# A change to a kernel

A Trainium2 kernel in raw Bass. Each change is traced through the code before it is run; then its result is given, and at the end why.

## The inputs

From the reference program:

~~~python
kernel_name = 'mk_gnn_ffn_d2_gnn_r8_62f190'
~~~

The reference program's inputs, by name, type and shape:

~~~text
x: float32 [6250, 256]
src: int32 [100000]
dst: int32 [100000]
edge_attr_256: float32 [100000, 256]
L0_gnn_W_f: float32 [256, 128]
L0_gnn_a_src_f: float32 [4, 32]
L0_gnn_a_dst_f: float32 [4, 32]
L0_gnn_b_f: float32 [128]
L0_gnn_W_b: float32 [256, 128]
L0_gnn_a_src_b: float32 [4, 32]
L0_gnn_a_dst_b: float32 [4, 32]
L0_gnn_b_b: float32 [128]
L0_gnn_W_fuse: float32 [256, 256]
L0_gnn_b_fuse: float32 [256]
L0_gnn_gamma: float32 [256]
L0_gnn_beta: float32 [256]
L0_gnn_run_mean: float32 [256]
L0_gnn_run_var: float32 [256]
L0_ffn_Wg: float32 [256, 8]
L0_ffn_bg: float32 [8]
L0_ffn_W1: float32 [8, 256, 512]
L0_ffn_b1: float32 [8, 512]
L0_ffn_W2: float32 [8, 512, 256]
L0_ffn_b2: float32 [8, 256]
L1_gnn_Wq: float32 [256, 256]
L1_gnn_bq: float32 [256]
L1_gnn_Wk: float32 [256, 256]
L1_gnn_bk: float32 [256]
L1_gnn_Wv: float32 [256, 256]
L1_gnn_bv: float32 [256]
L1_gnn_We: float32 [256, 256]
L1_gnn_Ws: float32 [256, 256]
L1_gnn_bs: float32 [256]
L1_ffn_W_fx: float32 [256, 512]
L1_ffn_b_fx: float32 [512]
L1_ffn_W_x: float32 [256, 512]
L1_ffn_b_x: float32 [512]
L1_ffn_W_slice: float32 [64, 64]
L1_ffn_b_slice: float32 [64]
L1_ffn_W_q: float32 [64, 64]
L1_ffn_W_k: float32 [64, 64]
L1_ffn_W_v: float32 [64, 64]
L1_ffn_W_out: float32 [512, 256]
L1_ffn_b_out: float32 [256]
L1_ffn_temperature: float32 [1, 8, 1, 1]
~~~

## The kernel

This version passes the check below. Parts that the changes do not touch are left out, as marked.

~~~python
import concourse.bass as bass
from concourse import mybir
from contextlib import ExitStack
FP32 = mybir.dt.float32
BF16 = mybir.dt.bfloat16
I32 = mybir.dt.int32
ALU = mybir.AluOpType
ACT = mybir.ActivationFunctionType
AX = mybir.AxisListType
P = 128
N, D = 6250, 256
E = 100000
NI = -(-N // P)
NG, GT = 7, 7
assert NG * GT == NI
B = 8
T = 784
# ... lines 18 to 21 left out
H, C = 8, 32
DEN, MX = H * C, H * C + H
SW = H * C + 2 * H
# ... lines 25 to 29 left out
class Chip:
    def semaphores(self, phase, prefix):
        made = []
        def semaphore(name):
# ... lines 34 to 53 left out
    c.nc.vector.tensor_scalar(w["rstd"][:, 0:n], w["mv"][:, 0:n, 1], LN_EPS, None, ALU.add).then_inc(sqrt_in, 1)
# ... lines 55 to 98 left out
def layer0_tables(c):
    nc, A = c.nc, c.A
    with ExitStack() as s:
        sb = lambda n, shape, dt=FP32: s.enter_context(nc.sbuf_tensor(n, shape, dt))
        sem = lambda n: s.enter_context(nc.semaphore(n))
        pb = lambda n: s.enter_context(nc.psum_tensor(n, [P, 512], FP32))
# ... lines 105 to 108 left out
        xln = sb("t_xln", [P, GT, D])
        xT = sb("t_xT", [P, 2, GT * P])
        row = sb("t_row", [P, 2, GT, TW])
        psT = [pb("t_psT0"), pb("t_psT1")]
        psO = [pb("t_psO0"), pb("t_psO1")]
        loaded, zeroed, wt, wtc, wa, ready = (sem("t_" + n) for n in ("ld", "z", "wt", "wtc", "wa", "rdy"))
        vin, root, xr, tr, tc, mm, oc, st = (sem("t_" + n) for n in ("vin", "root", "xr", "tr", "tc", "mm", "oc", "st"))
# ... lines 116 to 203 left out
def sort_edges(c):
    nc, A = c.nc, c.A
    U = 2
    with ExitStack() as s:
        sb = lambda n, shape, dt=FP32: s.enter_context(nc.sbuf_tensor(n, shape, dt))
# ... lines 209 to 220 left out
        with ExitStack() as s1:
            sb1 = lambda n, shape, dt=FP32: s1.enter_context(nc.sbuf_tensor(n, shape, dt))
            sem = c.semaphores(s1, "h_")
            pb = lambda n: s1.enter_context(nc.psum_tensor(n, [P, 512], FP32))
# ... lines 225 to 349 left out
        def rank_pass(k, rec_out, only_if_unsorted):
            with ExitStack() as s2:
                sb2 = lambda n, shape, dt=FP32: s2.enter_context(nc.sbuf_tensor(f"s{k}_{n}", shape, dt))
                sem = c.semaphores(s2, f"s{k}_")
                pb = lambda n, shape=(P, 512), dt=FP32: s2.enter_context(nc.psum_tensor(f"s{k}_{n}", list(shape), dt))
# ... lines 355 to 363 left out
                psT = [pb(f"psT{u}", (P, 1024), BF16) for u in range(U)]
# ... lines 365 to 486 left out
def targets_logits(c):
    nc = c.nc
    with ExitStack() as s:
        sb = lambda n, shape, dt=FP32: s.enter_context(nc.sbuf_tensor(n, shape, dt))
        sem = c.semaphores(s, "a_")
# ... lines 492 to 494 left out
        rows = sb("a_rows", [P, 2, GT, 4])
        val = sb("a_val", [P, 2, T, 4])
        first = sb("a_first", [P, 2, TW])
        ld, rl, sc, fg, vl, chunk = (sem(n) for n in ("ld", "rl", "sc", "fg", "vl", "chunk"))
# ... lines 499 to 510 left out
        def _(pool):
            pool.wait_ge(ld, 64)
            pool.wait_ge(rl, 32)
            with pool.Fori(0, NG) as g:
# ... lines 515 to 517 left out
                for j in range(GT):
                    for d, st in enumerate((c.st_f, c.st_b)):
                        pool.indirect_dma_start(st, bass.IndirectOffsetOnAxis(ap=idx[:, d, j:j + 1], axis=0),
                                                rows[:, d, j, :], None).then_inc(sc, 16)
                pool.wait_ge(sc, (g + 1) * (2 * GT * 16))
                c.alone(pool)
            for d, (tab, col) in enumerate(((c.t1, 0), (c.t2, 1))):
                pool.indirect_dma_start(first[:, d, :], None, tab,
                                        bass.IndirectOffsetOnAxis(ap=c.rec[:, d, 0, col:col + 1], axis=0)).then_inc(fg, 16)
# ... lines 527 to 545 left out
def order_attributes(c):
    nc, A = c.nc, c.A
    U = 2
    with ExitStack() as s:
        sb = lambda n, shape, dt=FP32: s.enter_context(nc.sbuf_tensor("o_" + n, shape, dt))
        sem = c.semaphores(s, "o_")
        idx, rows = sb("idx", [P, U, B, 4], I32), sb("rows", [P, U, B, D])
        staged, so0, so1, g0, g1, free = (sem(n) for n in ("staged", "so0", "so1", "g0", "g1", "free"))
# ... lines 554 to 556 left out
        def _(pool):
            with pool.If(c.flag_on(pool) > 0):
                with pool.Fori(0, NBLK // U) as i:
                    for u in range(U):
                        pool.wait_ge(free, i * U + u + 1)
                        c.alone(pool)
                        nc.gpsimd.tensor_copy(idx[:, u], c.rec[:, 0, bass.ds((i * U + u) * B, B), :]).then_inc(staged, 1)
                        pool.wait_ge(staged, i * U + u + 1)
                        c.alone(pool)
                        for j in range(B):
                            pool.indirect_dma_start(rows[:, u, j, :], None, A["edge_attr_256"],
                                                    bass.IndirectOffsetOnAxis(ap=idx[:, u, j, 2:3], axis=0)).then_inc(got[u], 16)
        @block.sync
        def _(sp):
            with sp.If(c.flag_on(sp) > 0):
                sp.sem_inc(free, U)
                with sp.Fori(0, NBLK // U) as i:
                    for u in range(U):
                        sp.wait_ge(got[u], (i + 1) * (16 * B))
                        sp.dma_start(c.ea_sorted.rearrange("(p t) w -> p (t w)", p=P)[:, bass.ds((i * U + u) * (B * D), B * D)],
                                     rows[:, u, :, :]).then_inc(so[u], 16)
                        sp.wait_ge(so[u], (i + 1) * 16)
                        sp.sem_inc(free, 1)
def edge_pass(c, layer):
# ... lines 581 to 584 left out
    with ExitStack() as s:
        sb = lambda n, shape, dt=FP32: s.enter_context(nc.sbuf_tensor(f"e{layer}_{n}", shape, dt))
        sem = c.semaphores(s, f"e{layer}_")
        pb = lambda n: s.enter_context(nc.psum_tensor(f"e{layer}_{n}", [P, 512], FP32))
# ... lines 589 to 591 left out
        else:
# ... lines 593 to 595 left out
            psT = [pb(f"psT{n}") for n in range(4)]
# ... lines 597 to 600 left out
        ex = sb("ex", [P, 2, H, B])
# ... lines 602 to 605 left out
        st = sb("st", [P, U, B, SW])
        ld, gat0, gat1, eg0, eg1, used, exd, cwd, dnd, std, act_st, so0, so1, free, dump, tp, tcp, ep, ed = (
            sem(n) for n in ("ld", "gat0", "gat1", "eg0", "eg1", "used", "exd", "cwd", "dnd", "std", "acts", "so0",
                             "so1", "free", "dump", "tp", "tcp", "ep", "ed"))
        gat, eg, so = [gat0, gat1], [eg0, eg1], [so0, so1]
        q_used = sem("q_used")
        staged, fxd, act_mt = sem("staged"), sem("fxd"), sem("act_mt")
# ... lines 613 to 615 left out
        def _(sp):
# ... lines 617 to 619 left out
            sp.dma_start(state[EP:EP + 1, :], st[0:1, 1, B - 1, :]).then_inc(so[1], 16)
            sp.wait_ge(so[1], 16)
            sp.sem_inc(free, 1)
            unsorted = c.flag_on(sp) if layer == 1 else None
            def load_attributes(b, u):
                at_ = bass.ds(b * (B * D), B * D)
                rows = lambda a: a.rearrange("(p t) w -> p (t w)", t=T)[:, at_]
                with sp.If(unsorted > 0):
                    sp.dma_start(ea[0:112, u, :, :], rows(c.ea_sorted[0:112 * T, :])).then_inc(eg[u], 16)
                    sp.dma_start(ea[112:P, u, :, :], rows(c.ea_sorted[112 * T:EP, :])).then_inc(eg[u], 16)
                with sp.Else():
                    sp.dma_start(ea[0:112, u, :, :], rows(A["edge_attr_256"][0:112 * T, :])).then_inc(eg[u], 16)
                    sp.dma_start(ea[112:P, u, :, :], rows(c.ea_tail)).then_inc(eg[u], 16)
            def store(i, u):
                blk = i * U + u
                sp.wait_ge(act_st, blk + 2)
                sp.dma_start(state[0:EP, :].rearrange("(p t) w -> p (t w)", p=P)[:, bass.ds(blk * (B * SW), B * SW)],
                             st[:, u, :, :]).then_inc(so[u], 16)
                sp.wait_ge(so[1 - u], (i + 1) * 16)
                sp.sem_inc(free, 1)
# ... lines 640 to 653 left out
        def _(pool):
            pool.sem_inc(used, U)
            pool.sem_inc(q_used, U)
# ... lines 657 to 681 left out
        def _(v):
# ... lines 683 to 691 left out
            if layer == 1:
                v.sem_inc(ed, 4)
            with v.Fori(0, NBLK // U) as i:
                for u in range(U):
# ... lines 696 to 723 left out
                    flat = lambda a: a.rearrange("p h b -> p (h b)")
# ... lines 725 to 730 left out
                    tt(ex[:, 0, :, :], ex[:, 0, :, :], mt[:, :, 1:B1], ALU.subtract).then_inc(exd, 1)
# ... lines 732 to 734 left out
                    wt = lambda h0, n: cw[:, 1, h0:h0 + n, 1:B1].rearrange("p h b -> p b h").unsqueeze(3).to_broadcast([P, B, n, C])
# ... lines 736 to 755 left out
        def _(act):
            act.sem_inc(act_st, 1)
            def transposed_attributes(blk):
                if layer == 1:
                    for m in range(4):
                        act.wait_ge(tp, blk * 4 + m + 1)
                        nc.scalar.activation(eaT[:, m, :, :, :].rearrange("p a b c -> p (a b c)"), psT[m][:, :],
                                             ACT.Copy).then_inc(tcp, 1)
            def one_block(blk, u, ahead):
                if ahead:
                    transposed_attributes(blk + 1)
                act.wait_ge(exd, blk + 1)
                nc.scalar.activation(cw[:, :, :, 1:B1].rearrange("p x h b -> p (x h) b"),
                                     ex[:].rearrange("p x h b -> p (x h) b"), ACT.Exp).then_inc(cwd, 1)
                act.wait_ge(cwd, blk + 1)
                nc.scalar.activation(fx[:].rearrange("p (h k) b -> p h k b", k=C),
                                     cw[:, 0, :, :].unsqueeze(2).to_broadcast([P, H, C, B1]), ACT.Copy).then_inc(fxd, 1)
# ... lines 773 to 775 left out
                nc.scalar.activation(st[:, u, :, DEN:MX].rearrange("p b h -> p h b"), den[:, :, 1:B1],
                                     ACT.Copy).then_inc(act_mt, 1)
                act.wait_ge(std, blk + 1)
                nc.scalar.activation(wv[:, :, 0], wv[:, :, B], ACT.Copy)
                nc.scalar.activation(st[:, u, :, 0:D], wv[:, :, 1:B1].rearrange("p n b -> p b n"),
                                     ACT.Copy).then_inc(act_st, 1)
# ... lines 782 to 787 left out
        if layer == 1:
            @block.tensor
            def _(pe):
                pe.wait_ge(ld, 16)
                with pe.Fori(0, NBLK // U) as i:
                    for u in range(U):
                        blk = i * U + u
                        pe.wait_ge(eg[u], (i + 1) * 32)
                        def turn(m):
                            for j in range(2):
                                for k in range(2):
                                    o = (2 * j + k) * P
                                    last = nc.tensor.transpose(psT[m][:, o:o + P], ea[:, u, 2 * m + j, k * P:(k + 1) * P],
                                                               c.ident[:])
                            last.then_inc(tp, 1)
# ... lines 803 to 814 left out
def join_tails(c, layer):
# ... lines 816 to 818 left out
    wd = hd * C
    with ExitStack() as s:
        sb = lambda n, shape, dt=FP32: s.enter_context(nc.sbuf_tensor(f"j{layer}_{n}", shape, dt))
        sem = c.semaphores(s, f"j{layer}_")
        pb = lambda n: s.enter_context(nc.psum_tensor(f"j{layer}_{n}", [P, 512], FP32))
        nxt = sb("nxt", [P, nd], I32)
        last, opened, key, first, before = (sb(n, [P, nd]) for n in ("last", "open", "key", "first", "before"))
# ... lines 826 to 833 left out
        nz, nl, kd, kr, mr, xd, fd, sd, gd = (sem(n) for n in ("nz", "nl", "kd", "kr", "mr", "xd", "fd", "sd", "gd"))
# ... lines 835 to 844 left out
        def _(v):
# ... lines 846 to 877 left out
            tt(fac[:], c.tail[:, MX:SW], top[:], ALU.subtract).then_inc(xd, 1)
# ... lines 879 to 896 left out
        def _(act):
            act.wait_ge(xd, 1)
            nc.scalar.activation(fac[:], fac[:], ACT.Exp).then_inc(fd, 1)
# ... lines 900 to 913 left out
def combine(c, layer):
# ... lines 915 to 917 left out
    wd = hd * C
    wc = wd + 2 * hd + 1
    parts = 3 if layer == 0 else 2
    with ExitStack() as s:
        sb = lambda n, shape, dt=FP32: s.enter_context(nc.sbuf_tensor(f"c{layer}_{n}", shape, dt))
        sem = c.semaphores(s, f"c{layer}_")
        pb = lambda n: s.enter_context(nc.psum_tensor(f"c{layer}_{n}", [P, 512], FP32))
# ... lines 925 to 939 left out
        ld, gat, tl, ohd, cm, ccd, xd, fd, used, tr, tc, mm, fs = (sem(n) for n in (
            "ld", "gat", "tl", "ohd", "cm", "ccd", "xd", "fd", "used", "tr", "tc", "mm", "fs"))
        catd = sem("catd")
        if layer == 0:
# ... lines 944 to 946 left out
            psT, psF = [pb("psT0"), pb("psT1")], [pb("psF0"), pb("psF1")]
# ... lines 948 to 950 left out
        def _(sp):
            for d in range(nd):
                sp.dma_start(endn[:, d, :], c.ends[d][1][0:NI * P].rearrange("(p i) -> p i", i=NI)).then_inc(ld, 16)
            if layer == 0:
# ... lines 955 to 959 left out
                with sp.Fori(0, NG) as g:
                    sp.wait_ge(used, g + 1)
                    for d, tab in enumerate((c.t1, c.t2)):
                        sp.dma_start(own[:, d, :, :],
                                     tab.rearrange("(p i) w -> p (i w)", i=NI)[:, bass.ds(g * (GT * TW), GT * TW)]).then_inc(tl, 16)
        @block.gpsimd
        def _(pool):
            pool.wait_ge(ld, nld)
            with pool.Fori(0, NG) as g:
# ... lines 969 to 972 left out
                for d in range(nd):
                    for j in range(GT):
                        pool.indirect_dma_start(r[:, d, j, :], None, c.state[layer],
                                                bass.IndirectOffsetOnAxis(ap=idx[:, d, j:j + 1], axis=0)).then_inc(gat, 16)
        @block.vector
        def _(v):
            tt, ts, copy = nc.vector.tensor_tensor, nc.vector.tensor_scalar, nc.vector.tensor_copy
            v.sem_inc(used, 1)
# ... lines 981 to 995 left out
            with v.Fori(0, NG) as g:
# ... lines 997 to 1060 left out
                flat = lambda a: a.rearrange("p i d -> p (i d)")
                if layer == 0:
                    tt(num[:], num[:], vec[:, 0, :].unsqueeze(1).to_broadcast([P, GT, D]), ALU.add).then_inc(catd, 1)
                    v.sem_inc(used, 1)
                    for j in range(GT):
                        v.wait_ge(mm, g * GT + j + 1)
# ... lines 1067 to 1071 left out
                else:
                    tt(xg, xg, flat(num[:]), ALU.add).then_inc(used, 1)
                v.drain()
        @block.scalar
        def _(act):
            if layer == 0:
                act.wait_ge(xd, 1)
                nc.scalar.activation(vec[:, 3, :], vec[:, 3, :], ACT.Sqrt).then_inc(fd, 1)
            x0 = 1 if layer == 0 else 0
            with act.Fori(0, NG) as g:
                for n in range(nd * GT):
                    act.wait_ge(cm, g * (nd * GT) + n + 1)
                    nc.scalar.activation(cc[:, n // GT, n % GT, :], psC[n % 2][:, 0:wc], ACT.Copy).then_inc(ccd, 1)
                act.wait_ge(xd, g + 1 + x0)
                nc.scalar.activation(xa[:].rearrange("p a b i h -> p (a b i h)"),
                                     xa[:].rearrange("p a b i h -> p (a b i h)"), ACT.Exp).then_inc(fd, 1)
                if layer == 0:
                    for j in range(GT):
                        act.wait_ge(tr, g * GT + j + 1)
                        nc.scalar.activation(cT[:, :, j * P:(j + 1) * P],
                                             psT[j % 2][:, 0:2 * P].rearrange("p (k n) -> p k n", k=2), ACT.Copy).then_inc(tc, 1)
        @block.tensor
        def _(pe):
            pe.wait_ge(ld, nld)
            with pe.Fori(0, NG) as g:
# ... lines 1097 to 1102 left out
                if layer == 0:
                    pe.wait_ge(catd, g + 1)
                    for j in range(GT):
                        if j >= 2:
                            pe.wait_ge(tc, g * GT + j - 1)
                        for k in range(2):
                            last = nc.tensor.transpose(psT[j % 2][:, k * P:(k + 1) * P], num[:, j, k * P:(k + 1) * P], c.ident[:])
                        last.then_inc(tr, 1)
                    for j in range(GT):
                        pe.wait_ge(tc, g * GT + j + 1)
                        if j >= 2:
                            pe.wait_ge(fs, g * GT + j - 1)
                        for k in range(2):
                            last = nc.tensor.matmul(psF[j % 2][:, 0:D], cT[:, k, j * P:(j + 1) * P], wf[:, k, :],
                                                    start=(k == 0), stop=(k == 1))
                        last.then_inc(mm, 1)
                pe.wait_ge(ccd, (g + 1) * (nd * GT))
def normalize_group(c, v, w, xln, g, vin, root, xr):
    layernorm_stats(c, v, w, lambda j: c.x[:, bass.ds((g * GT + j) * D, D)], GT, vin, root, g + 1)
# ... lines 1122 to 1127 stand in the diff
    for j in range(GT):
        act.wait_ge(tr, g * GT + j + 1)
        c.nc.scalar.activation(xT[:, :, j * P:(j + 1) * P], psT[j % 2][:, 0:2 * P].rearrange("p (k n) -> p k n", k=2),
                               ACT.Copy).then_inc(tc, 1)
def transposes(c, pe, xln, g, xr, tr, tc, psT):
    for j in range(GT):
        pe.wait_ge(xr, g * GT + j + 1)
        if j >= 2:
            pe.wait_ge(tc, g * GT + j - 1)
        for k in range(2):
            last = c.nc.tensor.transpose(psT[j % 2][:, k * P:(k + 1) * P], xln[:, j, k * P:(k + 1) * P], c.ident[:])
        last.then_inc(tr, 1)
def experts(c):
    nc, A = c.nc, c.A
# ... lines 1142 to 1146 left out
    with ExitStack() as s:
        sb = lambda n, shape, dt=FP32: s.enter_context(nc.sbuf_tensor("m_" + n, shape, dt))
        sem = c.semaphores(s, "m_")
        pb = lambda n: s.enter_context(nc.psum_tensor("m_" + n, [P, 512], FP32))
# ... lines 1151 to 1153 left out
        w = {"stats": sb("st", [P, GT, 6]), "mv": sb("mv", [P, GT, 2]), "rstd": sb("rs", [P, GT])}
        xln, xT = sb("xln", [P, GT, D]), sb("xT", [P, 2, 2, GT * P])
# ... lines 1156 to 1163 left out
        ld, lw, vin, root, xr, tr, tc, gd, md, mt_, mc, bt, ba, hp, gelud, yd, ya = (sem(n) for n in (
            "ld", "lw", "vin", "root", "xr", "tr", "tc", "gd", "md", "mt", "mc", "bt", "ba", "hp", "gelud", "yd", "ya"))
        block = s.enter_context(nc.Block())
        def all_groups(eng, unit, step):
            def group(g, par, ahead):
                for u in range(UNITS):
                    unit(g, par, u)
                    if ahead and u:
                        step(g + 1, 1 - par, u)
            for n in range(1, UNITS):
                step(0, 0, n)
            with eng.Fori(0, NG // 2) as i:
# ... lines 1176 to 1197 left out
        def _(v):
# ... lines 1199 to 1201 left out
            v.sem_inc(ya, 2)
            def step(g, par, n):
                if n == STATS:
                    for j in range(GT):
                        nc.vector.bn_stats(w["stats"][:, j, :], c.x[:, bass.ds((g * GT + j) * D, D)])
                    v.drain()
                    for j in range(GT):
                        nc.vector.bn_aggr(w["mv"][:, j, :], w["stats"][:, j, :])
                    v.drain()
                    ts(w["rstd"][:], w["mv"][:, :, 1], LN_EPS, None, ALU.add).then_inc(vin, 1)
                elif n == SCALE:
                    v.wait_ge(root, g + 1)
                    nc.vector.reciprocal(w["rstd"][:], w["rstd"][:])
                    v.drain()
                    for j in range(GT):
                        ts(xln[:, j, :], c.x[:, bass.ds((g * GT + j) * D, D)], w["mv"][:, j, 0:1],
                           w["rstd"][:, j:j + 1], ALU.subtract, ALU.mult).then_inc(xr, 1)
                elif n == GATE:
                    v.wait_ge(gd, g + 1)
                    tt(gate[:], psM[0][:, 0:GT * EXP].rearrange("p (i e) -> p i e", e=EXP),
                       bg[:].unsqueeze(1).to_broadcast([P, GT, EXP]), ALU.add)
                    v.drain()
                    gj = gate[:].unsqueeze(2).to_broadcast([P, GT, EXP, EXP])
                    gi = gate[:].unsqueeze(3).to_broadcast([P, GT, EXP, EXP])
                    tt(gt[:], gj, gi, ALU.is_gt)
                    tt(eq[:], gj, gi, ALU.is_equal)
                    v.drain()
                    tt(eq[:], eq[:], lower[:].unsqueeze(1).to_broadcast([P, GT, EXP, EXP]), ALU.mult)
                    v.drain()
                    tt(gt[:], gt[:], eq[:], ALU.add)
                    v.drain()
                    nc.vector.tensor_reduce(rank[:], gt[:], AX.X, ALU.add)
                    v.drain()
                    ts(mask[:, par], rank[:], 1.5, None, ALU.is_lt).then_inc(md, 1)
                elif BIAS <= n < BIAS + 4:
                    for j in pairs[n - BIAS]:
                        v.wait_ge(bt, g * GT + j + 1)
                        xj = c.x[:, bass.ds((g * GT + j) * D, D)]
                        tt(xj, psM[j % 2][:, 0:D], xj, ALU.add).then_inc(ba, 1)
                    v.drain()
# ... lines 1242 to 1253 left out
        def _(act):
            act.wait_ge(ld, 16 * (3 + 3 * EXP))
            def step(g, par, n):
                if n == STATS + 1:
                    act.wait_ge(vin, g + 1)
                    nc.scalar.activation(w["rstd"][:], w["rstd"][:], ACT.Sqrt).then_inc(root, 1)
                elif TURN <= n < TURN + 4:
                    for j in pairs[n - TURN]:
                        act.wait_ge(tr, g * GT + j + 1)
                        nc.scalar.activation(xT[:, par, :, j * P:(j + 1) * P],
                                             psM[j % 2][:, 0:2 * P].rearrange("p (k n) -> p k n", k=2), ACT.Copy).then_inc(tc, 1)
                elif n == MASK:
                    for q, (t0, m) in enumerate(halves):
                        act.wait_ge(mt_, g * 2 + q + 1)
                        nc.scalar.activation(maskT[:, t0 * P:(t0 + m) * P], psM[q][0:EXP, 0:m * P], ACT.Copy).then_inc(mc, 1)
# ... lines 1269 to 1276 left out
        def _(pe):
            mm = nc.tensor.matmul
            pe.wait_ge(ld, 16 * (3 + 3 * EXP))
            pe.sem_inc(gelud, HC)
            def step(g, par, n):
                if TURN <= n < TURN + 4:
                    if n == TURN and not isinstance(g, int):
                        pe.wait_ge(ba, g * GT)
                    for j in pairs[n - TURN]:
                        pe.wait_ge(xr, g * GT + j + 1)
                        if j >= 2:
                            pe.wait_ge(tc, g * GT + j - 1)
                        for k in range(2):
                            last = nc.tensor.transpose(psM[j % 2][:, k * P:(k + 1) * P], xln[:, j, k * P:(k + 1) * P], c.ident[:])
                        last.then_inc(tr, 1)
                elif n == GATE:
                    pe.wait_ge(tc, (g + 1) * GT)
                    for j in range(GT):
                        for k in range(2):
                            last = mm(psM[0][:, j * EXP:(j + 1) * EXP], xT[:, par, k, j * P:(j + 1) * P], wg[:, k, :],
                                      start=(k == 0), stop=(k == 1))
                    last.then_inc(gd, 1)
                elif n == MASK:
                    pe.wait_ge(md, g + 1)
                    for q, (t0, m) in enumerate(halves):
                        for j in range(m):
                            last = nc.tensor.transpose(psM[q][0:EXP, j * P:(j + 1) * P], mask[:, par, t0 + j, :], c.ident[:])
                        last.then_inc(mt_, 1)
                elif BIAS <= n < BIAS + 4:
                    pe.wait_ge(mc, g * 2 + 2)
                    for j in pairs[n - BIAS]:
                        if j >= 2:
                            pe.wait_ge(ba, g * GT + j - 1)
                        mm(psM[j % 2][:, 0:D], maskT[:, j * P:(j + 1) * P], b2[:], start=True, stop=True).then_inc(bt, 1)
            def hidden(g, par, u):
                t0, n = halves[u % 2]
                for k in range(HC):
                    pe.wait_ge(gelud, (g * UNITS + u) * HC + k + 1)
                    for q in range(2):
                        last = mm(psH[k][:, 0:n * P], w1[:, u // 2, q, k * P:(k + 1) * P],
                                  xT[:, par, q, t0 * P:(t0 + n) * P], start=(q == 0), stop=(q == 1))
                    last.then_inc(hp, 1)
            def output(g, u):
                t0, n = halves[u % 2]
                pe.wait_ge(gelud, (g * UNITS + u) * HC + 2 * HC)
                for t in range(t0, t0 + n):
                    y = (u // 2) * GT + t
                    pe.wait_ge(ya, g * (EXP * GT) + y + 1)
                    for k in range(HC):
                        last = mm(psY[y % 2][:, 0:D], hT[:, u % 2, k, (t - t0) * P:(t - t0 + 1) * P], w2[:, u // 2, k, :],
                                  start=(k == 0), stop=(k == HC - 1))
                    last.then_inc(yd, 1)
            def unit(g, par, u):
                hidden(g, par, u)
                if u:
                    output(g, u - 1)
                if u == UNITS - 1:
                    output(g, u)
            all_groups(pe, unit, step)
def layer1_tables(c):
    nc, A = c.nc, c.A
    with ExitStack() as s:
        sb = lambda n, shape, dt=FP32: s.enter_context(nc.sbuf_tensor("q_" + n, shape, dt))
        sem = c.semaphores(s, "q_")
# ... lines 1341 to 1402 stand in the diff
        rl = s.enter_context(nc.semaphore("r_ld"))
        block = s.enter_context(nc.Block())
        @block.sync
        def _(sp):
            sp.dma_start(c.rec[:, 0, :, :], c.rec_d.rearrange("(p t) w -> p t w", p=P)).then_inc(rl, 16)
            sp.wait_ge(rl, 16)
        @block.vector
        def _(v):
            v.wait_ge(rl, 16)
            k = c.rec[:, 0, :, 0]
            nc.vector.memset(c.sep[:, 0, 0:1], 0.0)
            nc.vector.tensor_tensor(c.sep[:, 0, 1:T], k[:, 1:T], k[:, 0:T - 1], ALU.is_equal)
            v.drain()
            nc.vector.tensor_scalar(c.sep[:], c.sep[:], 1.0, BIG, ALU.subtract, ALU.mult)
            v.drain()
SH, SG, SC = 8, 64, 64
SQ = SH * SG // P
def slice_attention(c):
    nc, A = c.nc, c.A
    ones = D
    XW = D + 1
    with ExitStack() as s:
        sb = lambda n, shape, dt=FP32: s.enter_context(nc.sbuf_tensor("f_" + n, shape, dt))
        sem = c.semaphores(s, "f_")
# ... lines 1427 to 1432 left out
        wc, bc = sb("wc", [P, 2, 512]), sb("bc", [P, 512])
        with ExitStack() as s1:
# ... lines 1435 to 1437 left out
            ld, t1, t1c, w1, td = (sem(n) for n in ("ld", "t1", "t1c", "w1", "td"))
            block = s1.enter_context(nc.Block())
            @block.sync
            def _(sp):
# ... lines 1442 to 1448 left out
                with nc.allow_non_contiguous_dma("biases one word per partition"):
# ... lines 1450 to 1456 left out
            def _(pe):
                pe.wait_ge(ld, 192)
                for h in range(SH):
                    for k in range(2):
                        o = ((h % 2) * 2 + k) * P
                        last = nc.tensor.transpose(psA[h // 2][0:SC, o:o + P], wx[:, k, h * SC:(h + 1) * SC], c.ident[:])
# ... lines 1463 to 1471 left out
            def _(act):
                act.wait_ge(t1, 1)
                for q in range(4):
                    last = nc.scalar.activation(wxT[:, 2 * q:2 * q + 2, :, :].rearrange("p a b c -> p (a b c)"),
                                                psA[q][0:SC, :], ACT.Copy)
                last.then_inc(t1c, 1)
            @block.vector
            def _(v):
                tt, ts = nc.vector.tensor_tensor, nc.vector.tensor_scalar
                v.wait_ge(ld, 192)
                ts(temp[:], temp[:], 0.1, 5.0, ALU.max, ALU.min)
                v.drain()
                nc.vector.reciprocal(temp[:], temp[:])
                v.wait_ge(w1, 1)
                v.drain()
                hg = lambda a: a.rearrange("p (h g) -> p h g", g=SG)
                it = temp[:].unsqueeze(2).to_broadcast([P, SH, SG])
                for k in range(2):
                    tt(hg(wc[:, k, :]), hg(psW[k][:, :]), it, ALU.mult)
                tt(hg(bc[:]), hg(psB[:, :]), bsl[:].unsqueeze(1).to_broadcast([P, SH, SG]), ALU.add)
                v.drain()
# ... lines 1493 to 1505 stand in the diff
            psL = [pb2("psL0"), pb2("psL1")]
# ... lines 1507 to 1520 stand in the diff
                               allow_small_or_imprecise_dtypes=True).then_inc(ri, 1)
# ... lines 1522 to 1593 stand in the diff
        ow = sb("ow", [P, SQ, D])
        with ExitStack() as s3:
            sb3 = lambda n, shape, dt=FP32: s3.enter_context(nc.sbuf_tensor("f3_" + n, shape, dt))
            pb3 = lambda n: s3.enter_context(nc.psum_tensor("f3_" + n, [P, 512], FP32))
            sh = sb3("sh", [SG, SH, XW])
            shT = sb3("shT", [P, 2, SH, SG])
            rn, nm = sb3("rn", [SG, SH]), sb3("nm", [SG, SH])
            tok, bt = sb3("tok", [SG, SH, SC]), sb3("bt", [SG, SH, SC])
            tokT, qT, kT = sb3("tokT", [SC, SH, SG]), sb3("qT", [SC, SH, SG]), sb3("kT", [SC, SH, SG])
            vv = sb3("vv", [SG, SH, SC])
            at, atT = sb3("at", [SG, SH, SG]), sb3("atT", [SG, SH, SG])
            mx, dn = sb3("mx", [SG, SH]), sb3("dn", [SG, SH])
            oT = sb3("oT", [SC, SH, SG])
            owh = sb3("owh", [SG, SH, D])
            ps = [pb3(f"ps{n}") for n in range(8)]
            mv, step, back, fin = (sem("3" + n) for n in ("mv", "step", "back", "fin"))
# ... lines 1610 to 1623 left out
            def _(pe):
                mm, turn = nc.tensor.matmul, nc.tensor.transpose
                pe.wait_ge(mv, 32)
                for k in range(2):
                    for h in range(SH):
                        last = turn(ps[k][:, h * SG:(h + 1) * SG], sh[:, h, k * P:(k + 1) * P], c.ident[0:SG, 0:SG])
                last.then_inc(step, 1)
                pe.wait_ge(back, 1)
                for h in range(SH):
                    for k in range(2):
                        last = mm(ps[2][0:SG, h * SC:(h + 1) * SC], shT[:, k, h, :], wfx[:, k, h * SC:(h + 1) * SC],
                                  start=(k == 0), stop=(k == 1))
                last.then_inc(step, 1)
                pe.wait_ge(back, 2)
                for h in range(SH):
                    last = turn(ps[3][0:SC, h * SG:(h + 1) * SG], tok[:, h, :], c.ident[0:SG, 0:SG])
                last.then_inc(step, 1)
                pe.wait_ge(back, 3)
                mm(ps[4][0:SC, :], wqkv[:, 0, :], f3(tokT[:]), start=True, stop=True)
# ... lines 1643 to 1645 left out
                last.then_inc(step, 1)
# ... lines 1647 to 1649 left out
                last.then_inc(step, 1)
# ... lines 1651 to 1653 left out
                last.then_inc(step, 1)
# ... lines 1655 to 1657 left out
                last.then_inc(step, 1)
# ... lines 1659 to 1661 left out
                last.then_inc(step, 1)
            @block.scalar
            def _(act):
                act.wait_ge(back, 5)
                nc.scalar.activation(f3(at[:]), f3(at[:]), ACT.Exp).then_inc(mv, 1)
            @block.vector
            def _(v):
# ... lines 1669 to 1671 left out
                v.wait_ge(step, 1)
# ... lines 1673 to 1679 left out
                v.wait_ge(step, 2)
# ... lines 1681 to 1684 left out
                v.wait_ge(step, 3)
                copy(f3(tokT[:]), ps[3][0:SC, :]).then_inc(back, 1)
                v.wait_ge(step, 4)
# ... lines 1688 to 1690 left out
                v.wait_ge(step, 5)
                nc.vector.tensor_reduce(mx[:], h3(ps[7][0:SG, :]), AX.X, ALU.max)
                v.drain()
                tt(at[:], h3(ps[7][0:SG, :]), hsc(mx[:]), ALU.subtract).then_inc(back, 1)
# ... lines 1695 to 1699 left out
                tt(at[:], at[:], hsc(dn[:]), ALU.mult).then_inc(back, 1)
                v.wait_ge(step, 6)
                copy(f3(atT[:]), ps[0][0:SG, :]).then_inc(back, 1)
                v.wait_ge(step, 7)
                copy(f3(oT[:]), ps[1][0:SC, :]).then_inc(back, 1)
                v.wait_ge(step, 8)
# ... lines 1706 to 1709 left out
        with ExitStack() as s4:
            wtT = s4.enter_context(nc.sbuf_tensor("f4_wtT", [P, 2, SQ, GT * P], FP32))
            psO = [s4.enter_context(nc.psum_tensor(f"f4_psO{n}", [P, 512], FP32)) for n in range(GT)]
            lw0, lw1, mmd, od, so = (sem("4" + n) for n in ("lw0", "lw1", "mm", "od", "so"))
# ... lines 1714 to 1716 left out
            def _(sp):
                for g in range(NG):
                    if g >= 2:
                        sp.wait_ge(mmd, g - 1)
                    sp.dma_start(wtT[:, g % 2, :, :], c.wT[:, g * SQ * GT * P:(g + 1) * SQ * GT * P]).then_inc(lw[g % 2], 16)
                sp.wait_ge(od, NG)
                full = (P - 1) * NI
                for p0, p1 in slices_of(0, P - 1):
                    sp.dma_start(c.out[p0 * NI:p1 * NI, :].rearrange("(p i) d -> p (i d)", i=NI), c.x[p0:p1, :]).then_inc(so, 16)
# ... lines 1726 to 1728 left out
            def _(pe):
                for g in range(NG):
                    pe.wait_ge(lw[g % 2], 16 * (g // 2 + 1))
                    if g:
                        pe.wait_ge(od, g)
# ... lines 1734 to 1739 left out
            def _(v):
# ... lines 1741 to 1744 left out
                for g in range(NG):
# ... lines 1746 to 1749 left out
                    last.then_inc(od, 1)
# ... lines 1751 to 1761 left out
    c.wT = dram("wT", (P, SQ * NI * P))
    c.kv, c.q = dram("kv", (NI * P, 512)), dram("q", (NI * P, D))
    with ExitStack() as s:
        sb = lambda n, shape, dt=FP32: s.enter_context(nc.sbuf_tensor(n, shape, dt))
        c.x = sb("x", [P, NI * D])
        c.ident, c.tri, c.triT, c.cols = (sb(n, [P, P]) for n in ("ident", "tri", "triT", "cols"))
        c.identb, c.colsb = sb("identb", [P, P], BF16), sb("colsb", [P, P], BF16)
        c.zrow, c.one = sb("zrow", [P, 2 * D]), sb("one", [P, 1])
# ... lines 1770 to 1821 left out
~~~

## The check

Each version is built for the chip and then run in the instruction-level simulator with its race detector on. The run must end, and the outputs must be finite and agree with the reference within bounds. A version can fail by a data race, a semaphore race, a deadlock, NaN or inf, wrong values, a read of memory that it has not written, or a refusal by the build. The simulator fills memory that was never written with NaN and refuses most reads of bytes that still belong to an earlier tile. The race detector takes semaphore waits and drains, with what follows from them, as order. Queue order serves between TensorE's matmuls and transposes, except in the row-tile case below; on another engine it does not order a compute instruction's write after an earlier compute instruction's read, whatever the distance. It also counts as data races, when nothing orders them, two engines on one PSUM bank and 32-partition quadrant, reads included; two matmuls from different row tiles of one tiling mode into one bank and quadrant; and two Pool instructions in which different Q7 cores both read or both write the same 16 partitions, the cores being counted from each operand's start partition. A wait on an engine's compute instruction covers its earlier compute instructions. Most reads of SBUF or PSUM bytes last written under another tensor's name are refused, padding included.

## Change 1, to the kernel above

~~~diff
--- before.py
+++ after.py
@@ -1122,6 +1122,12 @@
     for j in range(GT):
         c.nc.vector.tensor_scalar(xln[:, j, 0:D], c.x[:, bass.ds((g * GT + j) * D, D)], w["mv"][:, j, 0:1],
                                   w["rstd"][:, j:j + 1], ALU.subtract, ALU.mult).then_inc(xr, 1)
+def over_groups(eng, prepare, step):
+    prepare(0, 0)
+    with eng.Fori(0, NG // 2) as i:
+        for par in range(2):
+            step(i * 2 + par, par, True)
+    step(NG - 1, 0, False)
 def root_and_copies(c, act, w, g, vin, root, tr, tc, psT, xT):
     act.wait_ge(vin, g + 1)
     c.nc.scalar.activation(w["rstd"][:], w["rstd"][:], ACT.Sqrt).then_inc(root, 1)
@@ -1341,62 +1347,92 @@
         pb = lambda n: s.enter_context(nc.psum_tensor("q_" + n, [P, 512], FP32))
         wall, ball = sb("w", [P, 2, 4 * D]), sb("b", [P, 4 * D])
         w = {"stats": sb("st", [P, GT, 6]), "mv": sb("mv", [P, GT, 2]), "rstd": sb("rs", [P, GT])}
-        xln, xT = sb("xln", [P, GT, D]), sb("xT", [P, 2, GT * P])
-        qrow, kvrow, srow = sb("qrow", [P, GT, D]), sb("kvrow", [P, GT, 2 * D]), sb("srow", [P, GT, D])
+        xln, xT = sb("xln", [P, GT, D]), sb("xT", [P, 2, 2, GT * P])
+        qrow, kvrow, srow = sb("qrow", [P, 2, GT, D]), sb("kvrow", [P, 2, GT, 2 * D]), sb("srow", [P, GT, D])
         psT = [pb("psT0"), pb("psT1")]
         psO = [[pb(f"psO{r}{n}") for n in range(2)] for r in range(2)]
-        ld, vin, root, xr, tr, tc, mm, od, rows, st = (sem(n) for n in (
-            "ld", "vin", "root", "xr", "tr", "tc", "mm", "od", "rows", "st"))
+        ld, vin, root, xr, tr, tc, mm, od, rows, st0, st1 = (sem(n) for n in (
+            "ld", "vin", "root", "xr", "tr", "tc", "mm", "od", "rows", "st0", "st1"))
+        st = [st0, st1]
         block = s.enter_context(nc.Block())
         @block.sync
         def _(sp):
             for n, (wn, bn) in enumerate((("Wq", "bq"), ("Wk", "bk"), ("Wv", "bv"), ("Ws", "bs"))):
                 sp.dma_start(wall[:, :, n * D:(n + 1) * D], A["L1_gnn_" + wn].rearrange("(k p) n -> p k n", p=P)).then_inc(ld, 16)
                 sp.dma_start(ball[:, n * D:(n + 1) * D], row_bcast(A["L1_gnn_" + bn], 0, D)).then_inc(ld, 16)
-            with sp.Fori(0, NG) as g:
+            sp.sem_inc(st0, 32)
+            sp.sem_inc(st1, 32)
+            def step(g, par, ahead):
                 sp.wait_ge(rows, g + 1)
-                sp.dma_start(c.q.rearrange("(p i) w -> p (i w)", i=NI)[:, bass.ds(g * (GT * D), GT * D)], qrow[:]).then_inc(st, 16)
+                sp.dma_start(c.q.rearrange("(p i) w -> p (i w)", i=NI)[:, bass.ds(g * (GT * D), GT * D)],
+                             qrow[:, par]).then_inc(st[par], 16)
                 sp.dma_start(c.kv.rearrange("(p i) w -> p (i w)", i=NI)[:, bass.ds(g * (2 * GT * D), 2 * GT * D)],
-                             kvrow[:]).then_inc(st, 16)
-            sp.wait_ge(st, 32 * NG)
+                             kvrow[:, par]).then_inc(st[par], 16)
+            over_groups(sp, lambda g, par: None, step)
+            sp.wait_ge(st0, 32 * (NG // 2 + 2))
+            sp.wait_ge(st1, 32 * (NG // 2 + 1))
         @block.vector
         def _(v):
             tt = nc.vector.tensor_tensor
             v.wait_ge(ld, 128)
-            with v.Fori(0, NG) as g:
+            def prepare(g, par):
                 normalize_group(c, v, w, xln, g, vin, root, xr)
+            def step(g, par, ahead):
+                if ahead:
+                    v.wait_ge(tr, (g + 1) * GT)
+                    prepare(g + 1, 1 - par)
+                v.wait_ge(st[par], (g // 2 + 1) * 32 if isinstance(g, int) else (g - par) * 16 + 32)
                 for j in range(GT):
                     v.wait_ge(mm, g * GT + j + 1)
                     o = psO[j % 2]
-                    tt(qrow[:, j, :], o[0][:, 0:D], ball[:, 0:D], ALU.add)
-                    tt(kvrow[:, j, 0:D], o[0][:, D:2 * D], ball[:, D:2 * D], ALU.add)
-                    tt(kvrow[:, j, D:2 * D], o[1][:, 0:D], ball[:, 2 * D:3 * D], ALU.add)
+                    tt(qrow[:, par, j, :], o[0][:, 0:D], ball[:, 0:D], ALU.add)
+                    tt(kvrow[:, par, j, 0:D], o[0][:, D:2 * D], ball[:, D:2 * D], ALU.add)
+                    tt(kvrow[:, par, j, D:2 * D], o[1][:, 0:D], ball[:, 2 * D:3 * D], ALU.add)
                     tt(srow[:, j, :], o[1][:, D:2 * D], ball[:, 3 * D:4 * D], ALU.add).then_inc(od, 1)
                 v.drain()
-                nc.vector.tensor_scalar(qrow[:], qrow[:], float(C) ** -0.5, None, ALU.mult).then_inc(rows, 1)
+                nc.vector.tensor_scalar(qrow[:, par], qrow[:, par], float(C) ** -0.5, None, ALU.mult).then_inc(rows, 1)
                 xg = c.x[:, bass.ds(g * (GT * D), GT * D)]
                 tt(xg, xg, srow[:].rearrange("p i d -> p (i d)"), ALU.add)
                 v.drain()
-                v.wait_ge(st, (g + 1) * 32)
+            over_groups(v, prepare, step)
         @block.scalar
         def _(act):
-            with act.Fori(0, NG) as g:
-                root_and_copies(c, act, w, g, vin, root, tr, tc, psT, xT)
+            def root_of(g, par):
+                act.wait_ge(vin, g + 1)
+                nc.scalar.activation(w["rstd"][:], w["rstd"][:], ACT.Sqrt).then_inc(root, 1)
+                for j in range(GT):
+                    act.wait_ge(tr, g * GT + j + 1)
+                    nc.scalar.activation(xT[:, par, :, j * P:(j + 1) * P],
+                                         psT[j % 2][:, 0:2 * P].rearrange("p (k n) -> p k n", k=2), ACT.Copy).then_inc(tc, 1)
+            over_groups(act, root_of, lambda g, par, ahead: root_of(g + 1, 1 - par) if ahead else None)
         @block.tensor
         def _(pe):
             pe.wait_ge(ld, 128)
-            with pe.Fori(0, NG) as g:
-                transposes(c, pe, xln, g, xr, tr, tc, psT)
+            def turn(g, j):
+                pe.wait_ge(xr, g * GT + j + 1)
+                if j >= 2:
+                    pe.wait_ge(tc, g * GT + j - 1)
+                for k in range(2):
+                    last = nc.tensor.transpose(psT[j % 2][:, k * P:(k + 1) * P], xln[:, j, k * P:(k + 1) * P], c.ident[:])
+                last.then_inc(tr, 1)
+            def prepare(g, par):
                 for j in range(GT):
-                    pe.wait_ge(tc, g * GT + j + 1)
-                    if j >= 2:
-                        pe.wait_ge(od, g * GT + j - 1)
+                    turn(g, j)
+            def step(g, par, ahead):
+                pe.wait_ge(tc, (g + 1) * GT)
+                for j in range(GT):
+                    pe.wait_ge(od, g * GT + j + (1 if j else 2))
                     for n in range(2):
                         for k in range(2):
-                            last = nc.tensor.matmul(psO[j % 2][n][:, :], xT[:, k, j * P:(j + 1) * P],
+                            last = nc.tensor.matmul(psO[j % 2][n][:, :], xT[:, par, k, j * P:(j + 1) * P],
                                                     wall[:, k, n * 512:(n + 1) * 512], start=(k == 0), stop=(k == 1))
                     last.then_inc(mm, 1)
-                pe.wait_ge(od, (g + 1) * GT)
+                    if ahead and j:
+                        turn(g + 1, j - 1)
+                if ahead:
+                    turn(g + 1, GT - 1)
+            pe.sem_inc(od, 2)
+            over_groups(pe, prepare, step)
 def reload_edges(c):
     nc = c.nc
     with ExitStack() as s:
@@ -1493,13 +1529,13 @@
                 tt(hg(bc[:]), hg(bc[:]), it, ALU.mult)
                 v.drain()
         w = {"stats": sb("st", [P, GT, 6]), "mv": sb("mv", [P, GT, 2]), "rstd": sb("rs", [P, GT])}
-        xln, xT = sb("xln", [P, GT, XW]), sb("xT", [P, 2, GT * P])
+        xln, xT = sb("xln", [P, 2, GT, XW]), sb("xT", [P, 2, GT * P])
         real = sb("real", [P, NI])
         sums = sb("sums", [P, SQ, XW])
         with ExitStack() as s2:
             sb2 = lambda n, shape, dt=FP32: s2.enter_context(nc.sbuf_tensor("f2_" + n, shape, dt))
-            wt = sb2("wt", [P, GT, 512])
-            wtT = sb2("wtT", [P, SQ, GT * P])
+            wt = sb2("wt", [P, 2, GT, 512])
+            wtT = sb2("wtT", [P, 2, SQ, GT * P])
             mx, dn = sb2("mx", [P, GT, SH]), sb2("dn", [P, GT, SH])
             pb2 = lambda n: s2.enter_context(nc.psum_tensor("f2_" + n, [P, 512], FP32))
             psT = [pb2("psT0"), pb2("psT1")]
@@ -1507,14 +1543,20 @@
             psS = [pb2(f"psS{q}") for q in range(SQ)]
             ri, one, vin, root, xr, tr, tc, lg, lgd, ex, exd, wd, wr, wrc, acc, st, sd = (sem("2" + n) for n in (
                 "ri", "one", "vin", "root", "xr", "tr", "tc", "lg", "lgd", "ex", "exd", "wd", "wr", "wrc", "acc", "st", "sd"))
+            st1 = sem("2st1")
+            st = [st, st1]
             block = s2.enter_context(nc.Block())
             flat = lambda a: a.rearrange("p i n -> p (i n)")
             @block.sync
             def _(sp):
-                with sp.Fori(0, NG) as g:
+                sp.sem_inc(st[0], 16)
+                sp.sem_inc(st[1], 16)
+                def step(g, par, ahead):
                     sp.wait_ge(wrc, (g + 1) * GT)
-                    sp.dma_start(c.wT[:, bass.ds(g * (SQ * GT * P), SQ * GT * P)], wtT[:]).then_inc(st, 16)
-                sp.wait_ge(st, 16 * NG)
+                    sp.dma_start(c.wT[:, bass.ds(g * (SQ * GT * P), SQ * GT * P)], wtT[:, par]).then_inc(st[par], 16)
+                over_groups(sp, lambda g, par: None, step)
+                sp.wait_ge(st[0], 16 * (NG // 2 + 2))
+                sp.wait_ge(st[1], 16 * (NG // 2 + 1))
             @block.gpsimd
             def _(pool):
                 nc.gpsimd.iota(real[:], [[1, NI]], base=0, channel_multiplier=NI,
@@ -1522,72 +1564,92 @@
             @block.vector
             def _(v):
                 tt, ts = nc.vector.tensor_tensor, nc.vector.tensor_scalar
-                nc.vector.memset(xln[:, :, ones:XW], 1.0).then_inc(one, 1)
+                nc.vector.memset(xln[:, :, :, ones:XW], 1.0).then_inc(one, 1)
                 v.wait_ge(ri, 1)
                 ts(real[:], real[:], N - 0.5, None, ALU.is_lt)
                 v.drain()
                 hg = lambda a: a.rearrange("p i (h g) -> p (i h) g", g=SG)
                 ih = lambda a: a.rearrange("p i h -> p (i h)").unsqueeze(2).to_broadcast([P, GT * SH, SG])
-                with v.Fori(0, NG) as g:
-                    normalize_group(c, v, w, xln, g, vin, root, xr)
+                def logits(g, par):
                     for j in range(GT):
                         v.wait_ge(lg, g * GT + j + 1)
-                        tt(wt[:, j, :], psL[j % 2][:, :], bc[:], ALU.add).then_inc(lgd, 1)
-                    v.drain()
-                    nc.vector.tensor_reduce(mx[:], wt[:].rearrange("p i (h g) -> p i h g", g=SG), AX.X, ALU.max)
-                    v.drain()
-                    tt(hg(wt[:]), hg(wt[:]), ih(mx[:]), ALU.subtract).then_inc(ex, 1)
+                        tt(wt[:, par, j, :], psL[j % 2][:, :], bc[:], ALU.add).then_inc(lgd, 1)
+                    v.drain()
+                    nc.vector.tensor_reduce(mx[:], wt[:, par].rearrange("p i (h g) -> p i h g", g=SG), AX.X, ALU.max)
+                    v.drain()
+                    tt(hg(wt[:, par]), hg(wt[:, par]), ih(mx[:]), ALU.subtract).then_inc(ex, 1)
+                def prepare(g, par):
+                    normalize_group(c, v, w, xln[:, par], g, vin, root, xr)
+                    logits(g, par)
+                def step(g, par, ahead):
+                    if ahead:
+                        v.wait_ge(acc, g + 1)
+                        normalize_group(c, v, w, xln[:, 1 - par], g + 1, vin, root, xr)
                     v.wait_ge(exd, g + 1)
-                    nc.vector.tensor_reduce(dn[:], wt[:].rearrange("p i (h g) -> p i h g", g=SG), AX.X, ALU.add)
+                    nc.vector.tensor_reduce(dn[:], wt[:, par].rearrange("p i (h g) -> p i h g", g=SG), AX.X, ALU.add)
                     v.drain()
                     nc.vector.reciprocal(dn[:], dn[:])
                     v.drain()
                     tt(dn[:], dn[:], real[:, bass.ds(g * GT, GT)].unsqueeze(2).to_broadcast([P, GT, SH]), ALU.mult)
                     v.drain()
-                    tt(hg(wt[:]), hg(wt[:]), ih(dn[:]), ALU.mult).then_inc(wd, 1)
-                    v.drain()
-                    v.wait_ge(acc, g + 1)
+                    tt(hg(wt[:, par]), hg(wt[:, par]), ih(dn[:]), ALU.mult).then_inc(wd, 1)
+                    if ahead:
+                        logits(g + 1, 1 - par)
+                over_groups(v, prepare, step)
                 v.wait_ge(sd, 1)
                 for q in range(SQ):
                     nc.vector.tensor_copy(sums[:, q, :], psS[q][:, 0:XW])
                 v.drain()
             @block.scalar
             def _(act):
-                with act.Fori(0, NG) as g:
+                def exps(g, par):
+                    act.wait_ge(ex, g + 1)
+                    nc.scalar.activation(flat(wt[:, par]), flat(wt[:, par]), ACT.Exp).then_inc(exd, 1)
+                def prepare(g, par):
                     root_and_copies(c, act, w, g, vin, root, tr, tc, psT, xT)
-                    act.wait_ge(ex, g + 1)
-                    nc.scalar.activation(flat(wt[:]), flat(wt[:]), ACT.Exp).then_inc(exd, 1)
+                    exps(g, par)
+                def step(g, par, ahead):
+                    if ahead:
+                        root_and_copies(c, act, w, g + 1, vin, root, tr, tc, psT, xT)
+                    act.wait_ge(st[par], (g // 2 + 1) * 16 if isinstance(g, int) else (g - par) * 8 + 16)
                     for j in range(GT):
                         act.wait_ge(wr, g * GT + j + 1)
-                        nc.scalar.activation(wtT[:, :, j * P:(j + 1) * P],
+                        nc.scalar.activation(wtT[:, par, :, j * P:(j + 1) * P],
                                              psT[j % 2][:, :].rearrange("p (q n) -> p q n", q=SQ), ACT.Copy).then_inc(wrc, 1)
-                    act.wait_ge(st, (g + 1) * 16)
+                    if ahead:
+                        exps(g + 1, 1 - par)
+                over_groups(act, prepare, step)
             @block.tensor
             def _(pe):
                 mm = nc.tensor.matmul
                 for q in range(SQ):
                     mm(psS[q][:, 0:XW], c.zrow[:, 0:P], c.zrow[:, 0:XW], start=True, stop=False)
                 pe.wait_ge(one, 1)
-                with pe.Fori(0, NG) as g:
-                    transposes(c, pe, xln, g, xr, tr, tc, psT)
+                pe.sem_inc(acc, 1)
+                pe.sem_inc(lgd, 2)
+                def prepare(g, par):
+                    transposes(c, pe, xln[:, par], g, xr, tr, tc, psT)
                     for j in range(GT):
                         pe.wait_ge(tc, g * GT + j + 1)
-                        if j >= 2:
-                            pe.wait_ge(lgd, g * GT + j - 1)
+                        pe.wait_ge(lgd, g * GT + j + (1 if j else 2))
                         for k in range(2):
                             last = mm(psL[j % 2][:, :], xT[:, k, j * P:(j + 1) * P], wc[:, k, :], start=(k == 0), stop=(k == 1))
                         last.then_inc(lg, 1)
+                def step(g, par, ahead):
+                    if ahead:
+                        prepare(g + 1, 1 - par)
                     pe.wait_ge(wd, g + 1)
                     for j in range(GT):
                         if j >= 2:
                             pe.wait_ge(wrc, g * GT + j - 1)
                         for q in range(SQ):
-                            last = nc.tensor.transpose(psT[j % 2][:, q * P:(q + 1) * P], wt[:, j, q * P:(q + 1) * P], c.ident[:])
+                            last = nc.tensor.transpose(psT[j % 2][:, q * P:(q + 1) * P], wt[:, par, j, q * P:(q + 1) * P], c.ident[:])
                         last.then_inc(wr, 1)
                         for q in range(SQ):
-                            last = mm(psS[q][:, 0:XW], wt[:, j, q * P:(q + 1) * P], xln[:, j, :], start=False, stop=False)
+                            last = mm(psS[q][:, 0:XW], wt[:, par, j, q * P:(q + 1) * P], xln[:, par, j, :], start=False, stop=False)
                     last.then_inc(acc, 1)
                     pe.wait_ge(wrc, (g + 1) * GT)
+                over_groups(pe, prepare, step)
                 for q in range(SQ):
                     last = mm(psS[q][:, 0:XW], c.zrow[:, 0:P], c.zrow[:, 0:XW], start=False, stop=True)
                 last.then_inc(sd, 1)
~~~

### Trace

**Step 1. The diff, hunk by hunk.**
- `over_groups`: new helper. It calls `prepare(0,0)`, then three loop trips of two steps (g = 0..5), then `step(6,0,False)`.
- `layer1_tables` buffers: `xT`, `qrow` and `kvrow` gain a parity dimension; `xln` and `srow` stay single; `st` becomes `st0`, `st1`.
- Its sync part: seeds of 32 on each `st`, and stores from `[:, par]`.
- Its vector part: the normalisation of g+1 runs before the sums of g.
- Its scalar part: `root_of` writes `xT[:, par]`.
- Its tensor part: `turn(g+1, ·)` sits between matmuls, and `od` is seeded with 2.
- `slice_attention` buffers: `xln`, `wt` and `wtT` are doubled, and `st1` is added.
- Its five engine bodies: same pipelining, with seeds of 1 on `acc`, 2 on `lgd` and 16 on each `st`.

**Step 2. Store semaphores in layer1_tables.** Can a row buffer be overwritten during its store? The vector waits `(g - par) * 16 + 32`: 32 at g=0 and g=1, 64 at g=2 and g=3, 96 at g=4 and g=5. At g=6 the int form gives (3+1)*32 = 128. After the seed of 32 each group adds 16+16, so `st0` is 64 after group 0 and 128 after groups 0, 2, 4. Each wait needs every increment issued so far on that semaphore. The next pair of stores is issued only after `rows`, which follows the wait. The final waits are 160 = 32+4*32 and 128 = 32+3*32. The counts agree.

**Step 3. The seed itself.** `sp.sem_inc(st0, 32)` makes a DMA semaphore nonzero before its first DMA. The Trainium skill's DMA page advises a dedicated semaphore that is 0 at first DMA use, waited on in multiples of 16. All values here stay multiples of 16, and the seed precedes the DMAs on the same sequencer. Whether the build or simulator enforces the zero start is not in the printed lines. This remains a residual risk, with no arithmetic fault behind it.

**Step 4. PSUM reuse of `psO`.** `pe.sem_inc(od, 2)` shifts the count. At g=0, j=0 and j=1 both wait 2, which the seed meets. j=2 waits 3, so the vector has read j=0 from the same bank pair. At g=1, j=0 waits 9, so all seven reads of g=0 are done; this is needed because j=6 also used pair 0. j=1 waits 9 as well, and its previous user was j=5. At g=6, j=0 waits 44 = 42+2. Each `od` increment sits on the last of the four reads, so it covers them. The seed is ordered on PE before its waits, and vector increments follow `mm`, so no other increment can stand in for the intended one.

**Step 5. `psT` and `xT` in layer1_tables.** `turn(g+1,0)` has no `tc` wait of its own. The step opens with `pe.wait_ge(tc, (g + 1) * GT)`, so every copy of g has left both `psT` banks; `turn(g+1,2)` waits for the copy of j=0. ACT writes `xT[:, 1-par]` for g+1 only after `tr` from `turn(g+1,0)`. PE issues that after all matmuls of g-1, the last readers of that half. MATMULs complete in program order on TensorE, which the tensor-engine page of the Trainium skill states. So that overwrite is ordered.

**Step 6. Single `xln`, statistics, `c.x` and `srow`.** Does `prepare(g+1)` overwrite `xln` while PE transposes g? `v.wait_ge(tr, (g + 1) * GT)` precedes it: 7 at g=0, 42 at g=5. That chain also starts from the `xr` increments, so the previous scaling's reads of `mv` and `rstd` are finished before they are rewritten. The inside of `layernorm_stats` is partly left out. `c.x` for g+1 is read before the residual of g is written, in a different column range. The write to group g's columns follows `mm`, hence follows `xr` of g. `srow` is read before the closing `v.drain()`, so its next write is ordered.

**Step 7. Deadlock in layer1_tables.** Vector step g first needs `tr` of g and ACT's root for g+1. ACT reaches that root after the copies of g. PE's first two matmuls need neither the vector's sums of g nor `turn(g+1)`. `turn(g+1,0)` needs `xr`, produced before the sums; matmul j=2 needs the sum of j=0, produced next. No cycle appears at g=0, g=3 or g=5, and g=6 has no lookahead.

**Step 8. slice_attention stores.** ACT waits `(g - par) * 8 + 16`: 16, 16, 32, 32, 48, 48, then 64 at g=6. The seed is 16 and each group adds 16, so g=2 needs group 0's store. The finals 80 and 64 match four and three stores. SP waits `wrc` at (g+1)*7 before reading `wtT[:, par]`.

**Step 9. `xln`, `wt`, `mx`, `dn`.** In step g the vector rewrites `xln[:, 1-par]`, last read by the accumulations of g-1. `v.wait_ge(acc, g + 1)` with a seed of 1 means g finished steps: at g=1 it is 2, so step 0 is done. The same wait protects `wt[:, 1-par]`, since the accumulations follow the transposes on PE. The ones column is written in both halves by the memset over `[:, :, :, ones:XW]`, which PE awaits through `one`. `mx` is rewritten after `exd`, which follows the subtraction that read it. A `v.drain()` after the multiply by `dn` is removed; with lookahead, `logits` holds two drains before `dn` is written again. At g=6 nothing rewrites it.

**Step 10. Shared `psT` and single `xT` here.** `prepare(g+1)` begins after the previous step's `pe.wait_ge(wrc, ...)`, so the weight copies are out. Its seven `tc` waits end before `wt` is transposed into the same banks. ACT writes `xT` for g+1 after `tr` of g+1, behind the matmuls of g on PE. `psL` uses the same +2/+1 rule on `lgd` as step 4: g=1, j=0 waits 9.

**Step 11. Deadlock here.** PE in `prepare(g+1)` stalls at j=2 until the vector's `logits(g+1)`. The vector reaches it after `exd` for g, which ACT issued at the end of its step g-1 (or in its prepare). ACT in step g does the g+1 copies, then waits `wr`, which PE gives once prepare ends and `wd` of g is in. `exps(g+1)` comes after, and only vector step g+1 needs it. The first trip passes on the seeded `acc`; the last needs no prepare.

**Step 12. Space and legality.** Growth in the first phase is 7168+7168+14336 = 28,672 bytes per partition. In the second it is 7196+14336+14336 = 35,868. The visible parts reach about 140 to 150 KB; the full total cannot be formed because allocations are left out. PSUM stays at six and eight banks. Vector instructions keep one PSUM input each, and slices keep their old shapes within a parity.

**Step 13. Weighing.** No reuse lacks an ordering wait, and the counts meet at first, middle and last trips. The riskiest new access is the single `xln` rewritten ahead in layer1_tables, closed by `v.wait_ge(tr, (g + 1) * GT)`. What remains is the preloaded DMA semaphore and the unseen space total. A pass is expected.

Verdict before the run: it passes the check (chance of passing: 86 in 100).

### Result

The version passed the check.

## Why change 1 passed

A near version failed with a data race:

~~~text
PsumBankConflict: PSUM bank conflict (core 0): PE WRITE(q_psO00) and the earlier DVE READ(q_psO00) both use PSUM bank 2, partitions 0-31, and nothing orders them: the earlier instruction is DVE instruction #5550 and engine PE is only synchronized with DVE instructions through #5548.
Prior Instruction I-7390 : DVE TensorTensor out=[dt.float32@q_kvrow_set+3072:[[7168, 128], [1, 256]]] in=[dt.float32@q_psO00_set+256:[[512, 128], [1, 256]], dt.float32@q_b_set+256:[[1024, 128], [1, 256]]] op=AluOpType.add 
[cut]
~~~

From that version to this one:

~~~diff
--- before.py
+++ after.py
@@ -1422,5 +1422,5 @@
                 pe.wait_ge(tc, (g + 1) * GT)
                 for j in range(GT):
-                    pe.wait_ge(od, g * GT + j + 1)
+                    pe.wait_ge(od, g * GT + j + (1 if j else 2))
                     for n in range(2):
                         for k in range(2):
@@ -1632,5 +1632,5 @@
                     for j in range(GT):
                         pe.wait_ge(tc, g * GT + j + 1)
-                        pe.wait_ge(lgd, g * GT + j + 1)
+                        pe.wait_ge(lgd, g * GT + j + (1 if j else 2))
                         for k in range(2):
                             last = mm(psL[j % 2][:, :], xT[:, k, j * P:(j + 1) * P], wc[:, k, :], start=(k == 0), stop=(k == 1))
~~~

The place closest to breaking is `psO` across a group boundary. `GT` is 7 and banks go by `psO[j % 2]`, so j=6 of one group and j=0 of the next share pair 0, two tiles in a row. PE seeds `od` with 2.

In the near version `pe.wait_ge(od, g * GT + j + 1)` asks 8 at g=1, j=0: the seed and six sums, j=0 to 5. The read of j=6 is unordered. The message names that pair: DVE `q_kvrow_set+3072` is 6*512, so j=6, parity 0, reading `q_psO00`, against PE's write to `q_psO00`. PE being synchronized only through #5548, two instructions before #5550, fits j=5's increment (likely).

`(1 if j else 2)` raises the wait to 9, which needs all seven sums; j=1 already waited 9. The kernel before the change had unseeded counts and ended each group with `pe.wait_ge(od, (g + 1) * GT)`. The `lgd` line has the same count over `psL`; no printed run shows it failing.

The bank rule, reads included, comes from the message and the Trainium skill's PSUM page. That page reports an error status and wrong data for such collisions, so the near version could harm a chip run if the two accesses meet there (not run).

The trace in hindsight. The forecast was right. Step 4 decided it: seed 2, wait 9 at g=1, j=0, "needed because j=6 also used pair 0". Step 10 carried the count to `lgd`. Both recount correctly, as do the store counts and the growth of 28,672 and 35,868 bytes.

Step 1 is false in one place: "Its five engine bodies: same pipelining"; the diff leaves the gpsimd body as it was, so four bodies are pipelined.

Step 3 is too weak in one place: "advises a dedicated semaphore that is 0". The Trainium skill's DMA page says it must be 0 at first DMA use; here it is 32 or 16. The pass settles that build and simulator accept this, and that space suffices; it does not settle the chip.

Step 6 rested partly on the left-out inside of `layernorm_stats`, and step 12's total on left-out allocations.

To carry over. When a per-group wait is replaced by a seeded running count over two banks chosen by `j % 2`, recount the first tile of the second group: with an odd group size it reuses the bank of the tile just before it and needs one more increment, unless another wait already covers that tile's read.
